# A change to a kernel

A Trainium2 kernel in raw Bass. Each change is traced through the code before it is run; then its result is given, and at the end why.

## The inputs

From the reference program:

~~~python
kernel_name = 'mk_flamingo_gated_d1_seqx_r8_79acd5'
~~~

The reference program's inputs, by name, type and shape:

~~~text
x: float32 [2, 512, 128]
ctx_1024: float32 [2, 154, 128]
g_xattn: float32 [1]
g_ffn: float32 [1]
L0_xattn_Wq: float32 [128, 128]
L0_xattn_Wk: float32 [128, 128]
L0_xattn_Wv: float32 [128, 128]
L0_xattn_Wo: float32 [128, 128]
L0_ffn_Wr: float32 [128, 8]
L0_ffn_W1: float32 [8, 128, 512]
L0_ffn_b1: float32 [8, 512]
L0_ffn_W2: float32 [8, 512, 128]
L0_ffn_b2: float32 [8, 128]
~~~

## The kernel

This version passes the check below. Parts that the changes do not touch are left out, as marked.

~~~python
from contextlib import ExitStack
import concourse.bass as bass
from concourse import mybir
F32 = mybir.dt.float32
F32R = mybir.dt.float32r
BF16 = mybir.dt.bfloat16
F16 = mybir.dt.float16
U32 = mybir.dt.uint32
ALU = mybir.AluOpType
ACT = mybir.ActivationFunctionType
AX = mybir.AxisListType
P = 128
B, S, D = 2, 512, 128
C = 154
H, HD = 16, 8
T = B * S
NT = T // P
QT = S // P
# ... lines 19 to 21 left out
E, F = 8, 512
FC = F // P
TOPK = 2
CAP = max(1, int(T * 1.25 / E))
SLOTS = TOPK * CAP
ST = -(-SLOTS // P)
STORED = E - 2
PLACES = (E * SLOTS // P + 1) * P
LAST = SLOTS - (ST - 1) * P
ROW = 132
SCALE = float(HD) ** -0.5
# ... lines 33 to 38 stand in the diff
SPLIT_FIRST = 4
ON_CHIP = 2
PICKED = 3
PRODUCTS = ((0, 0), (0, 1), (1, 0))
# ... lines 43 to 46 left out
def build(nc, x, ctxT, gx, gf, wqT, wkT, wvT, woT, wr, w1, b1T, w2, b2T, out):
    with ExitStack() as stack:
# ... lines 49 to 52 left out
        def sem(name):
            return stack.enter_context(nc.semaphore(name))
        slots = nc.dram_tensor("slots", (PLACES, ROW), F32, kind="Internal").ap()
        results = nc.dram_tensor("results", (TOPK * T, D), F32, kind="Internal").ap()
        X = sb("X", [P, NT, D])
        CT = sb("CT", [P, B, P + 4 * 32])
        WKQ = sb("WKQ", [P, 2 * D])
        WK, WQ = WKQ[:, 0:D], WKQ[:, D:2 * D]
        WV, WO = (sb(n, [P, D]) for n in ("WV", "WO"))
# ... lines 62 to 67 left out
        zeros = sb("zeros", [P, D])
        slot0 = sb("slot0", [P, ROW])
        identf = sb("identf", [P, P])
        identb = sb("identb", [P, P], BF16)
# ... lines 72 to 79 left out
        upto = sb("upto", [P, P], BF16)
        ones = sb("ones", [P, P], BF16)
# ... lines 82 to 111 left out
        p0 = p0_all[:, :].rearrange("p (t j q) -> p t j q", t=2, j=4)
# ... lines 113 to 120 left out
        attn = sb("attn", [P, QT, 2, 4 * 2 * HD])
        attnT = CT[:, :, :].rearrange("p b k -> p (b k)")
        gate = sb("gate", [P, 2])
        x1 = X
# ... lines 125 to 129 left out
        WOR = sb("WOR", [P, E])
        gated = WKQ[:, 0:D + E]
        std = sb("std", [P, NT])
        given = sb("given", [P, NT, E])
        logits = sb("logits", [P, NT, E])
        best = sb("best", [P, NT, E])
        best_at = sb("best_at", [P, NT, E], U32)
        onehot = sb("onehot", [P, NT, TOPK, E], BF16)
# ... lines 138 to 194 left out
        av = psum("av", [P, 512])
        turn = [psum(f"turn{n}", [P, 512]) for n in range(2)]
        x_in = [sem(f"x_in{b}") for b in range(B)]
        ctx_in, ctx_rep, wk_in, wv_in, wq_in, wo_in, small_in = (
            sem(n) for n in ("ctx_in", "ctx_rep", "wk_in", "wv_in", "wq_in", "wo_in", "small_in"))
# ... lines 200 to 202 left out
        consts1, consts2, consts3 = sem("consts1"), sem("consts2"), sem("consts3")
        laid = sem("laid")
        vec_step = sem("vec_step")
        var_ready, rstd_ready, xn_ready = sem("var_ready"), sem("rstd_ready"), sem("xn_ready")
# ... lines 207 to 209 left out
        kT_split, kTr_first, kTr_ready, k_ready = sem("kT_split"), sem("kTr_first"), sem("kTr_ready"), sem("k_ready")
        xnT_ps, xnT_ready, q_ps, q_high, q_ready = (
            sem(n) for n in ("xnT_ps", "xnT_ready", "q_ps", "q_high", "q_ready"))
# ... lines 213 to 219 stand in the diff
        cleared, zeroed = sem("cleared"), sem("zeroed")
        gate_ready = sem("gate_ready")
        rows_ready = sem("rows_ready")
        onehot_ready, slot_ready = sem("onehot_ready"), sem("slot_ready")
        centre_ready, router_ready, gated_ready = sem("centre_ready"), sem("router_ready"), sem("gated_ready")
# ... lines 225 to 230 stand in the diff
        sel_ready, rows_high, rows_split = sem("sel_ready"), sem("rows_high"), sem("rows_split")
        xs_in = [sem(f"xs_in{e}") for e in range(E)]
        xsT_high = sem("xsT_high")
# ... lines 234 to 240 left out
        choice_in = [[sem(f"choice_in{k}{h}") for h in range(2)] for k in range(TOPK)]
        fin_ready, stored = sem("fin_ready"), sem("stored")
        x_d = x.rearrange("(n p) d -> p n d", p=P)
        out_d = out.rearrange("(n p) d -> p n d", p=P)
        res_d = results.rearrange("(g p n) d -> p g n d", g=TOPK, p=P)
# ... lines 246 to 254 stand in the diff
        maxima_first = maxima_todo[:shares[0]]
        FIRST_HEADS = 6
        def maxima_beside(g, n):
            todo = maxima_todo[sum(shares[:g + 1]):sum(shares[:g + 2])]
            cut = (0, 1, 2, 3, 4, 5, None) if g else (0, 1, 2, 4, 5, 6, None)
            return todo[cut[n]:cut[n + 1]]
        FOLD = (3, 5, 7)
        turns = shares[0] * ["maximum"] + [("pack", 0)]
        for g in range(NG + 1):
# ... lines 264 to 273 stand in the diff
            h, c = divmod(t - QT, 2)
            return sc[:, 1 + h, c * (D + E):c * (D + E) + D]
        def last_logits(t):
# ... lines 277 to 283 stand in the diff
            sp.dma_start(X[:, 0:QT, :], x_d[:, 0:QT, :]).then_inc(x_in[0], 16)
            sp.dma_start(CT[:, :, 0:C], ctxT[:, :, 0:C]).then_inc(ctx_in, 16)
            sp.dma_start(CT[:, :, C:CP], ctxT[:, :, 0:CP - C]).then_inc(ctx_in, 16)
            sp.dma_start(X[:, QT:NT, :], x_d[:, QT:NT, :]).then_inc(x_in[1], 16)
            sp.dma_start(WV[:, :], wvT).then_inc(wv_in, 16)
            sp.wait_ge(zero_ready, 1)
            sp.dma_start(slots.rearrange("(p n) r -> p n r", p=P),
                         slot0[:, :].unsqueeze(1).to_broadcast([P, PLACES // P, ROW])).then_inc(laid, 16)
            def clear_table(g):
                sp.dma_start(res_d[:, g], zeros[:, :].unsqueeze(1).to_broadcast([P, NT, D])).then_inc(laid, 16)
            for g in range(TOPK):
# ... lines 295 to 299 left out
            sp.dma_start(WO[:, :], woT).then_inc(wo_in, 16)
            sp.dma_start(B2[:, :], b2T).then_inc(wo_in, 16)
            for e in range(E):
                if 2 <= e < SPLIT_FIRST:
                    sp.wait_ge(w_split, e - 1)
                if e == SPLIT_FIRST:
                    sp.wait_ge(pv_done, NG - 1)
                if e == SPLIT_FIRST + 2:
                    sp.wait_ge(pv_done, NG)
                sp.dma_start(w1_whole(e), w1[e]).then_inc(w_in[e], 16)
                sp.dma_start(w2_whole(e), w2[e].rearrange("(c p) d -> p c d", p=P)).then_inc(w_in[e], 16)
            sp.wait_ge(sent, 16 * NT * TOPK)
# ... lines 312 to 326 left out
        def _(pool):
# ... lines 328 to 349 left out
            def packing(dst, part_of):
                for pair, part in enumerate(part_of):
                    m = dst[:, part, :, :, pair, :]
                    last = pool.affine_select(out=m, in_=m, compare_op=ALU.not_equal, fill=1.0, base=0,
# ... lines 354 to 403 left out
            pool.memset(upto[:, :], 1.0).then_inc(upto_cleared, 1)
# ... lines 405 to 421 left out
            pool.iota(rows[:, :, D], pattern=[[1, NT]], base=0, channel_multiplier=NT,
                      allow_small_or_imprecise_dtypes=True).then_inc(consts3, 1)
            def split_weights(n):
# ... lines 425 to 428 left out
                last = pool.tensor_tensor(part[:, 1], w, part[:, 0], ALU.subtract)
                if n % 2:
                    last.then_inc(w_split, 1)
            def later_keys(g):
                pool.wait_ge(sc_free, 3 * g + 2)
                m = p0[:, g % 2, :, 0:P]
                pool.affine_select(out=m, in_=m, compare_op=ALU.is_ge, fill=0.0, base=0,
                                   pattern=[[0, 4], [1, P]], channel_multiplier=-1).then_inc(masked, 1)
            def send(k, t, choices=range(TOPK)):
                pool.wait_ge(slot_ready, k + 1)
                pool.wait_ge(ediff_ready, k + 1)
                pool.wait_ge(rows_ready, 1 if k == 0 else 2 + t - QT)
                for c in (TOPK * t + n for n in choices):
                    nc.gpsimd.indirect_dma_start(
# ... lines 443 to 450 stand in the diff
                    split_weights(2 * g)
                    split_weights(2 * g + 1)
                if g == SPLIT_FIRST:
                    pool.wait_ge(pool_step, steps[0])
                    pool.iota(token_row, pattern=[[1, NT], [NT, P]], base=0, channel_multiplier=0,
# ... lines 456 to 466 stand in the diff
                pool.wait_ge(index_ready, 1 if e <= ON_CHIP else 2)
                pool.wait_ge(y_ready, e + 1)
                for n in range(ST):
                    m = P if n < ST - 1 else LAST
                    nc.gpsimd.indirect_dma_start(
                        out=results, out_offset=bass.IndirectOffsetOnAxis(ap=result_of[0:m, e, n:n + 1], axis=0),
                        in_=y[0:m, e % 2, n, :], in_offset=None,
                        bounds_check=TOPK * T - 1, oob_is_err=False).then_inc(back[e % 2], 16)
        @block.scalar
        def _(act):
# ... lines 477 to 484 left out
            act.activation(kT[:, :, :], sc1[:, 0:B * CP], ACT.Copy).then_inc(kT_ready, 1)
            def turned_rows(b):
                act.wait_ge(xnT_ps, b + 1)
                act.activation(xnT[:, b, :], sc[:, b, :], ACT.Copy).then_inc(xnT_ready, 1)
            def high_queries(b):
                act.wait_ge(q_ps, b + 1)
                act.activation(qT[:, 0, b, :], (sc[:, 2, :], sc1[:, :])[b], ACT.Copy).then_inc(q_high, 1)
# ... lines 492 to 498 left out
            def place_values():
                act.wait_ge(kv_ps, 2)
                act.wait_ge(zeroed, 1)
                act.activation(v0[:, :, :, 0:HD],
                               av[:, 0:B * D].rearrange("p (b h d) -> p b h d", b=B, h=H),
                               ACT.Copy).then_inc(v_ready, 1)
                for j in range(4):
                    q = slice(32 * j, 32 * j + C1)
                    last_keys = av[q, B * D:2 * B * D].rearrange("p (b j i d) -> p b j i d", b=B, j=4, i=4)
                    act.activation(v1[q, :, :, j, 0:HD], last_keys[:, :, j], ACT.Copy).then_inc(v_ready, 1)
# ... lines 509 to 511 left out
            def pack(g):
                act.wait_ge(q_packed_ps, g + 1)
                act.activation(q_pack[:, g % 4, g // 4, :], turn[turns.index(("pack", g)) % 2][:, :],
                               ACT.Copy).then_inc(q_packed, 1)
# ... lines 516 to 518 left out
            act.activation(gate[:, :], G[:, :], ACT.Tanh).then_inc(gate_ready, 1)
            def high_weights(e):
                act.wait_ge(w_in[e], 32)
                act.activation(w1_part[:, e, 0], w1_whole(e), ACT.Copy)
                act.activation(w2_part(e)[:, 0], w2_whole(e), ACT.Copy).then_inc(w_high, 1)
            def copy_values(pair):
                act.wait_ge(pv_done, 2 * pair + 2)
                if pair >= 2:
                    act.wait_ge(turn_full, fold_use(pair - 2))
                pieces = 1 if pair < NG // 2 - 1 else 2
                for n in range(pieces):
                    q = slice(S // pieces * n, S // pieces * (n + 1))
                    act.activation(oT[:, pair % 2, q], av[:, q], ACT.Copy).then_inc(oT_ready, 1)
            def exp_of_difference(k):
                tiles = slice(*blocks[k])
                act.wait_ge(diff_ready, k + 1)
                act.wait_ge(consts3, 2)
                act.activation(rows[:, tiles, D + 1], diff[:, tiles], ACT.Exp).then_inc(ediff_ready, 1)
            for g in range(NG):
# ... lines 538 to 540 left out
                for pair in range(2):
                    heads = slice(2 * pair, 2 * pair + 2)
                    act.wait_ge(sc_full, 3 * g + pair + 1)
                    act.activation(p0[:, t, heads, :], sc[:, heads, :], ACT.Exp,
# ... lines 545 to 556 stand in the diff
                act.activation(attnT[:, q], TURNED[h][:, q], ACT.Copy).then_inc(attnT_ready, 1)
            def normalised(tiles):
                act.wait_ge(shift_ready, 1)
                for t in range(*tiles):
                    act.activation(rows[:, t, 0:D], last_x1(t), ACT.Identity, bias=shift[:, t:t + 1],
                                   scale=rstd[:, t:t + 1]).then_inc(rows_ready, 1)
            def high_of_rows(t0, t1):
                tiles = slice(t0, t1)
                act.wait_ge(rows_ready, 1 + max(0, t1 - QT))
                act.activation(rows_part[:, 0, tiles, :], rows[:, tiles, 0:D], ACT.Copy).then_inc(rows_high, 1)
            def keep_residual(h):
                act.wait_ge(x1_ps, h + 1)
                act.activation(x1[:, slice(*HALVES[h]), :], sc[:, 1 + h, 0:2 * (D + E)].rearrange(
                    "p (t c) -> p t c", t=2)[:, :, 0:D], ACT.Copy).then_inc(x1_copied, 1)
# ... lines 571 to 580 left out
            def high_rows(e):
# ... lines 582 to 584 left out
                act.activation(xsT[:, e % 2, 0, :], gathered(e), ACT.Copy).then_inc(xsT_high, 1)
# ... lines 586 to 592 left out
            act.wait_ge(wo_in, 32)
# ... lines 594 to 626 left out
            for h in range(2):
                act.wait_ge(sum_ps, h + 1)
                act.activation(sumT[:, h, :], turn[h][:, :], ACT.Copy).then_inc(sum_copied, 1)
        @block.tensor
        def _(pe):
            uses, full = [0], [0]
            occupied = [None, None]
            def bank(reader=None):
                n = uses[0] % 2
                uses[0] += 1
                if occupied[n]:
                    pe.wait_ge(*occupied[n])
                if reader is None:
                    full[0] += 1
                    reader = (turn_free, full[0])
                occupied[n] = reader
                return turn[n]
            def fill(ps, n):
# ... lines 645 to 655 stand in the diff
                          zeros[:, :].unsqueeze(1).to_broadcast([P, n, P]), start=True, stop=True,
                          skip_group_check=True)
            pe.wait_ge(ctx_in, 32)
            pe.wait_ge(wk_in, 16)
# ... lines 660 to 689 left out
            use_of = {}
            def maxima(todo):
                for b, qt, h0, nh, keys in todo:
                    ps = bank()
                    use_of["maxima", 4 * b + h0 // 4] = full[0]
                    if h0 % 4 + nh > 4:
                        use_of["maxima", 4 * b + h0 // 4 + 1] = full[0]
                    o = ps[:, 0:nh * keys].rearrange("p (h k) -> p h k", h=nh)
                    mm = pe.matmul(o, qT[:, 0, b, qt * P:qt * P + P], kTr[:, b, h0:h0 + nh, 0:keys],
                                   start=True, stop=(qt >= 2), skip_group_check=True)
                    if qt == 0:
                        mm = pe.matmul(o, identb[:, :], mask_q[:, 0:nh, :], start=False, stop=True,
                                       skip_group_check=True)
                    if qt == 1:
                        mm = pe.matmul(o[:, :, P:C], identb[:, :], mask_q[:, 0:nh, 0:C1], start=False,
                                       stop=True, skip_group_check=True)
                    mm.then_inc(turn_full, 1)
# ... lines 707 to 716 left out
            def scores(g):
                b, i = divmod(g, 4)
                pe.wait_ge(q_packed, g + 1)
                if g:
                    pe.wait_ge(sc_free, 3 * g - 1)
                for j in range(4):
                    q = slice(32 * j, 32 * j + 32)
                    mm = pe.matmul(sc[:, j, :], k_pack[q, i, b, 0:P], q_pack[q, i, b, :], start=True, stop=True,
                                   skip_group_check=True)
                    if j % 2:
                        mm.then_inc(sc_full, 1)
            def last_scores(g):
                b, i = divmod(g, 4)
                if g:
                    pe.wait_ge(sc_free, 3 * g)
                pe.matmul(sc1[:, 0:Q1], k1[:, b, i].rearrange("p j k -> p (j k)"), q_pack[:, i, b, P:S],
                          start=True, stop=False, skip_group_check=True)
                pe.matmul(sc1[:, 0:32], identb[:, :], mask_k1[:, :], start=False, stop=True,
                          skip_group_check=True).then_inc(sc_full, 1)
            def values(g):
                b, i = divmod(g, 4)
# ... lines 738 to 744 stand in the diff
                              v0[:, b].rearrange("p h d -> p (h d)")[:, at:at + VW], p0[:, g % 2, j, :],
                              start=(g % 2 == 0), stop=False, skip_group_check=True)
            def last_values(g):
                b, i = divmod(g, 4)
                at = 4 * VW * i - HD * (i % 2)
                pe.matmul(av[:, P:S], v1[:, b].rearrange("p i j d -> p (i j d)")[:, at:at + 4 * VW], p1[:, g % 2, :],
                          start=False, stop=True, skip_group_check=True).then_inc(pv_done, 1)
            def fold_parts(pair):
                pe.wait_ge(oT_ready, pair + 1)
                ps = bank()
                for t in range(QT):
# ... lines 756 to 808 stand in the diff
                    pe.wait_ge(wo_in, 32)
                    pe.wait_ge(small_in, 64)
                    pe.wait_ge(centre_ready, 1)
                    pe.transpose(ps[:, 0:D], WO[:, :], identf[:, :])
                    mm = pe.matmul(ps[:, D:D + E], centre[:, :], WR[:, :], start=True, stop=True,
                                   skip_group_check=True)
                else:
                    pe.wait_ge(router_ready, 1)
                    for t in range(QT):
                        mm = pe.matmul(ps[:, t * E:t * E + E], xnT[:, part, t * P:t * P + P], WRC, start=(t == 0),
                                       stop=True, skip_group_check=True)
                    if part == 0:
                        mm = pe.matmul(ps[:, QT * E:QT * E + E], WOT, WRC, start=False, stop=True,
                                       skip_group_check=True)
                mm.then_inc(turn_full, 1)
            def pack(g):
# ... lines 825 to 827 left out
                pe.wait_ge(turn_free, use_of["maxima", g])
                pack_maxima(i, ps).then_inc(q_packed_ps, 1)
            def project_values():
# ... lines 831 to 833 left out
                for b in range(B):
                    pe.matmul(av[:, b * D:b * D + D], CT[:, b, 0:P], WV[:, :], start=(b == 0), stop=True,
                              skip_group_check=True)
# ... lines 837 to 859 left out
            pe.wait_ge(consts3, 1)
            for g in range(NG + 1):
# ... lines 862 to 865 left out
                maxima(maxima_beside(g, 0))
                if g < NG:
                    scores(g)
                maxima(maxima_beside(g, 1))
# ... lines 870 to 872 left out
                if g < NG:
                    last_scores(g)
                if g in FOLD:
                    fold_parts(FOLD.index(g))
# ... lines 877 to 890 stand in the diff
                    values(g - 1)
                maxima(maxima_beside(g, 4))
                if 1 <= g <= NG:
                    last_values(g - 1)
# ... lines 895 to 903 stand in the diff
                ps = gathered(e)
                pe.wait_ge(sel_ready, SELECTED[e, k])
                if k == 0:
                    pe.wait_ge(sc_free, 3 * NG)
                    pe.wait_ge(oT_ready, NG // 2 + 1)
                if e == ON_CHIP:
                    pe.wait_ge(turn_free, full[0])
                for part, ready in enumerate((rows_high, rows_split)):
                    for t in range(*blocks[k]):
# ... lines 913 to 926 left out
            def add_rows(h):
                tiles = slice(*HALVES[h])
                o = sc[:, 1 + h, 0:2 * (D + E)].rearrange("p (t c) -> p t c", t=2)
                pe.wait_ge(router_ready, 3)
                pe.matmul(o[:, :, 0:D], identf[:, :], X[:, tiles, :], start=True, stop=False, skip_group_check=True)
                pe.matmul(o[:, :, D:D + E], identf[:, :], given[:, tiles, :], start=False, stop=False,
                          skip_group_check=True)
            def fold_half(h):
                pe.wait_ge(oT_ready, NG // 2 + h)
# ... lines 936 to 944 left out
            def add_attention(h):
                pe.wait_ge(attnT_ready, h + 1)
                pe.wait_ge(gated_ready, 1)
                for c in range(2):
                    q = (2 * h + c) * P
                    mm = pe.matmul(sc[:, 1 + h, c * (D + E):(c + 1) * (D + E)], attnT[:, q:q + P], gated,
                                   start=False, stop=True, skip_group_check=True)
                mm.then_inc(x1_ps, 1)
            pe.wait_ge(sc_free, 3 * NG)
# ... lines 954 to 958 left out
            turn_attention(1)
            for h in range(2):
                add_attention(h)
# ... lines 962 to 968 stand in the diff
                pe.wait_ge(xs_in[e], 16)
                if e < ON_CHIP + 2:
                    pe.wait_ge(turn_free, full[0])
                else:
                    pe.wait_ge(xsT_ready, e - 1)
                for n in range(ST):
                    m = P if n < ST - 1 else LAST
                    mm = pe.transpose(ps[:, n * P:n * P + m], xs[0:m, e, n, 0:D], identf[0:m, 0:m])
# ... lines 977 to 1059 left out
        def _(dve):
            steps, uses, banks, norms = [0], [0], [0], [0]
# ... lines 1062 to 1065 left out
            def bank():
                uses[0] += 1
                dve.wait_ge(turn_full, uses[0])
                banks[0] += 1
                return turn[(banks[0] - 1) % 2]
            def pass_bank():
                banks[0] += 1
            def statistics(tiles, src):
                for t in range(*tiles):
                    last = dve.bn_stats(stats[:, t, :], src[:, t, :])
                step(last)
                for t in range(*tiles):
                    last = dve.bn_aggr(mean_var[:, t, :], stats[:, t, :])
                step(last)
                v = mean_var[:, slice(*tiles), 1]
                dve.tensor_scalar(v, v, EPS, None, ALU.add).then_inc(var_ready, 1)
            def layernorm(tiles, src, dst, ready):
                norms[0] += 1
                dve.wait_ge(rstd_ready, norms[0])
                for t in range(*tiles):
                    last = dve.tensor_scalar(dst[:, t, 0:D], src[:, t, :], mean_var[:, t, 0:1],
                                             rstd[:, t:t + 1], ALU.subtract, ALU.mult)
                last.then_inc(ready, 1)
            def maxima(todo):
                for b, qt, h0, nh, keys in todo:
                    ps = bank()
                    dve.tensor_reduce(top[:, qt, h0:h0 + nh, 3 * HD],
                                      ps[:, 0:nh * keys].rearrange("p (h k) -> p h k", h=nh),
                                      AX.X, ALU.max).then_inc(turn_free, 1)
            def normalise(pair):
                ps = bank()[:, :].rearrange("p (n d) -> p n d", d=VW)
                step(dve.reciprocal(inv[:, pair], ps[:, :, 2 * HD:2 * HD + 2]))
                dve.tensor_tensor(attn[:, :, pair % 2].rearrange("p t (j r d) -> p t j r d", j=4, r=2),
                                  ps[:, :, 0:2 * HD].rearrange("p (t j) (r d) -> p t j r d", t=QT, r=2),
# ... lines 1100 to 1110 stand in the diff
                    dve.tensor_copy(wo_wr[:, :], ps[:, 0:D + E]).then_inc(turn_free, 1)
                    dve.wait_ge(turn_free, uses[0])
                else:
                    tiles = slice(QT * part, QT * part + QT)
                    if part == 0:
                        dve.tensor_copy(WOR[:, :], ps[:, QT * E:QT * E + E])
                    dve.tensor_tensor(given[:, tiles, :], ps[:, 0:QT * E].rearrange("p (t e) -> p t e", e=E),
                                      std[:, tiles].unsqueeze(2).to_broadcast([P, QT, E]),
# ... lines 1119 to 1141 stand in the diff
                    last = dve.max(best[:, t, :], logits[:, t, :])
                return last
            def largest_at(k):
                for t in range(*blocks[k]):
                    last = dve.max_index(best_at[:, t, :], best[:, t, :], logits[:, t, :])
                return last
            def mark(k):
                t0, t1 = blocks[k]
                n = t1 - t0
                dve.wait_ge(consts3, 2)
                dve.tensor_tensor(onehot[:, t0:t1],
                                  expert_no[:, :].unsqueeze(1).unsqueeze(2).to_broadcast([P, n, TOPK, E]),
                                  best_at[:, t0:t1, 0:TOPK].unsqueeze(3).to_broadcast([P, n, TOPK, E]),
                                  ALU.is_equal).then_inc(onehot_ready, 1)
                dve.tensor_tensor(diff[:, t0:t1], best[:, t0:t1, 1], best[:, t0:t1, 0], ALU.subtract)
            def places_of_experts(k):
                t0, t1 = blocks[k]
                n = t1 - t0
                cols = slice(TOPK * t0, TOPK * t1)
                dve.wait_ge(onehot_ready, k + 1)
                step(dve.tensor_tensor(picked[:, cols, :].rearrange("p (t k) e -> p t (k e)", k=TOPK),
                                       onehot[:, t0:t1].rearrange("p t k e -> p t (k e)"),
                                       base[:, :, :].rearrange("p k e -> p (k e)").unsqueeze(1)
# ... lines 1165 to 1171 stand in the diff
                places_of_experts(k)
            def normalise_half(h):
                n = slice(8 * h, 8 * h + 8)
                ps = FOLDED[h].rearrange("p (n d) -> p n d", d=VW)[:, n]
                dve.wait_ge(fold_ps, h + 1)
                step(dve.reciprocal(inv[:, 3, n], ps[:, :, 2 * HD:2 * HD + 2]))
                dve.tensor_tensor(attn[:, 2 * h:2 * h + 2, 1].rearrange("p t (j r d) -> p t j r d", j=4, r=2),
                                  ps[:, :, 0:2 * HD].rearrange("p (t j) (r d) -> p t j r d", t=2, r=2),
                                  inv[:, 3, n].rearrange("p (t j) r -> p t j r", t=2).unsqueeze(4)
                                  .to_broadcast([P, 2, 4, 2, HD]),
                                  ALU.mult).then_inc(attn_ready, 1)
            def choose_last():
                tiles = range(*blocks[1])
                for h, pair in enumerate(HALVES):
# ... lines 1186 to 1188 left out
                    for t in range(*pair):
                        last = dve.max(best[:, t, :], last_logits(t))
                step(last)
                for t in tiles:
                    last = dve.bn_aggr(mean_var[:, t, :], stats[:, t, :])
                step(last)
                v = mean_var[:, slice(*blocks[1]), 1]
                dve.tensor_scalar(v, v, EPS, None, ALU.add).then_inc(var_ready, 1)
                for t in tiles:
                    last = dve.max_index(best_at[:, t, :], best[:, t, :], last_logits(t))
# ... lines 1199 to 1201 left out
            def select_rows(k, e, first=0, last_one=QT, done=True):
                dve.wait_ge(slot_ready, k + 1)
                t0 = blocks[k][0] + first
                t1 = blocks[k][0] + last_one
# ... lines 1206 to 1210 left out
                last = dve.tensor_tensor(part.rearrange("p t (c s) -> p t c s", c=TOPK),
# ... lines 1212 to 1222 left out
            def scale_difference(k):
                tiles = slice(*blocks[k])
                dve.tensor_tensor(diff[:, tiles], diff[:, tiles], rstd[:, tiles], ALU.mult).then_inc(diff_ready, 1)
            def place(k):
                t0, t1 = blocks[k]
                cols = slice(TOPK * t0, TOPK * t1)
                ps = bank()
                dve.tensor_tensor(picked[:, cols, :],
                                  ps[:, 0:(t1 - t0) * TOPK * E].rearrange("p (c e) -> p c e", e=E),
                                  onehot[:, t0:t1].rearrange("p t k e -> p (t k) e"),
                                  ALU.mult).then_inc(turn_free, 1)
                dve.wait_ge(turn_free, uses[0])
                step(dve.tensor_reduce(rank[:, cols], picked[:, cols, :], AX.X, ALU.add))
                dve.tensor_scalar(over[:, cols], rank[:, cols], float(CAP), FAR, ALU.is_gt, ALU.mult)
                step(dve.tensor_tensor(first[:, cols], first[:, cols], rank[:, cols], ALU.add))
                dve.tensor_tensor(slot_f[:, cols], first[:, cols], over[:, cols], ALU.add)
                dve.tensor_tensor(slot_of[:, cols], first[:, cols], over[:, cols],
                                  ALU.add).then_inc(slot_ready, 1)
# ... lines 1241 to 1248 left out
            dve.tensor_reduce(minus_one[:, :], minus_raw[:, :, :], AX.XY, ALU.add).then_inc(minus_ready, 1)
# ... lines 1250 to 1252 left out
            dve.tensor_tensor(kTr[:, 0, 0:FIRST_HEADS],
                              kT_part[:, 0, 0, 0:C].unsqueeze(1).to_broadcast([P, FIRST_HEADS, C]),
                              head_mask[:, :, :].rearrange("p i j -> p (i j)")[:, 0:FIRST_HEADS].unsqueeze(2)
                              .to_broadcast([P, FIRST_HEADS, C]), ALU.mult).then_inc(kTr_first, 1)
            layernorm((QT, NT), X, xn, xn_ready)
# ... lines 1258 to 1260 left out
                                  ALU.subtract).then_inc(q_ready, 1)
            low_queries(0)
            dve.wait_ge(zeroed, 2)
# ... lines 1264 to 1298 stand in the diff
                    dve.wait_ge(rstd_ready, 2)
                    dve.tensor_tensor(std[:, :], mean_var[:, :, 1], rstd[:, :], ALU.mult)
                    dve.tensor_scalar(centre[:, :], identf[:, :], -1.0 / D, None, ALU.add).then_inc(centre_ready, 1)
                    dve.wait_ge(centre_ready, 1)
                if g in ROUTER:
                    router(ROUTER[g])
                if g == SPLIT_FIRST:
                    dve.wait_ge(gate_ready, 1)
                    dve.tensor_scalar(gated[:, 0:D], WO[:, :], gate[:, 0:1], None, ALU.mult)
                    dve.tensor_scalar(gated[:, D:D + E], WOR[:, :], gate[:, 0:1], None,
                                      ALU.mult).then_inc(gated_ready, 1)
# ... lines 1310 to 1313 left out
            dve.wait_ge(rstd_ready, 4)
            last_tiles = slice(*blocks[1])
            dve.scalar_tensor_tensor(shift[:, last_tiles], mean_var[:, last_tiles, 0], -1.0, rstd[:, last_tiles],
                                     ALU.mult, ALU.mult).then_inc(shift_ready, 1)
# ... lines 1318 to 1322 left out
            def results_and_weights(batch):
# ... lines 1324 to 1327 left out
                dve.tensor_tensor(result_of[:, batch, :], xs[:, batch, :, D], table_row[:, batch, :],
                                  ALU.add).then_inc(index_ready, 1)
# ... lines 1330 to 1333 left out
                dve.scalar_tensor_tensor(slot_weight[:, batch, :], share[:, 1, batch, :], gate[:, 1:2],
                                         share[:, 2, batch, :], ALU.mult, ALU.mult).then_inc(weights_ready, 1)
# ... lines 1336 to 1462 left out
~~~

## The check

Each version is built for the chip and then run in the instruction-level simulator with its race detector on. The run must end, and the outputs must be finite and agree with the reference within bounds. A version can fail by a data race, a semaphore race, a deadlock, NaN or inf, wrong values, a read of memory that it has not written, or a refusal by the build. The simulator fills memory that was never written with NaN and refuses most reads of bytes that still belong to an earlier tile.

## Change 1, to the kernel above

~~~diff
--- before.py
+++ after.py
@@ -33,6 +33,7 @@
 NEG = -1e30
 EPS = 1e-5
 FAR = 8192.0
+FINITE = 3e38
 NG = 4 * B
 VW = 32
 ONES_AT = (2 * HD, HD + 1)
@@ -213,7 +214,7 @@
         turn_full, turn_free = sem("turn_full"), sem("turn_free")
         pack_ready = sem("pack_ready")
         sc_full, sc_free, pv_done = sem("sc_full"), sem("sc_free"), sem("pv_done")
-        masked = sem("masked")
+        masked, last_masked = sem("masked"), sem("last_masked")
         oT_ready = sem("oT_ready")
         w_high, w_split, w_late_split = sem("w_high"), sem("w_split"), sem("w_late_split")
         upto_cleared = sem("upto_cleared")
@@ -225,6 +226,7 @@
         fold_ps, attn_ready, attnT_ps, attnT_ready = (
             sem(n) for n in ("fold_ps", "attn_ready", "attnT_ps", "attnT_ready"))
         x1_ps, x1_copied = sem("x1_ps"), sem("x1_copied")
+        first_turned_ps, first_turned = sem("first_turned_ps"), sem("first_turned")
         diff_ready, ediff_ready = sem("diff_ready"), sem("ediff_ready")
         sent = sem("sent")
         shift_ready = sem("shift_ready")
@@ -246,9 +248,8 @@
         NPIECES = 4
         blocks = ((0, QT), (QT, NT))
         HALVES = ((QT, QT + 2), (QT + 2, NT))
-        BESIDE = [(5, 0, 0), (6, 0, 2)]
-        BEHIND = [(5, 0, 1), (6, 0, 3)]
-        ROUTER = {2: "weights", 3: 0, 5: 1}
+        FIRST_TURNED, FIRST_PLACED = 5, 6
+        ROUTER = {2: "weights", 3: 0, 4: 1}
         maxima_todo = [(b, qt, *h) for b in range(B) for i in range(4) for qt in range(QT)
                        for h in groups_of_heads(qt) if h[0] // 4 == i]
         shares = (7, 8, 6, 6, 6, 5, 5, 1)
@@ -264,10 +265,12 @@
             turns += ["maximum" for n in (0, 1) for _ in maxima_beside(g, n)]
             turns += [("fold", FOLD.index(g))] if g in FOLD else []
             turns += ["maximum" for _ in maxima_beside(g, 2)]
-            turns += ["after" for when, _, _ in BESIDE if when == g]
+            turns += [("turned", 0)] if g == FIRST_TURNED else []
             turns += [("pack", g + 1)] if g + 1 < NG else []
-            turns += ["maximum" for n in (3, 4, 5) for _ in maxima_beside(g, n)]
-            turns += ["after" for when, _, _ in BEHIND if when == g]
+            turns += ["maximum" for _ in maxima_beside(g, 3)]
+            turns += ["added", "added"] if g == FIRST_TURNED else []
+            turns += ["placed"] if g == FIRST_PLACED else []
+            turns += ["maximum" for n in (4, 5) for _ in maxima_beside(g, n)]
             turns += ["router"] if g in ROUTER else []
         FOLDED, TURNED = (sc[:, 3, :], sc1[:, :]), (sc[:, 0, :], av[:, :])
         def last_x1(t):
@@ -277,7 +280,7 @@
             h, c = divmod(t - QT, 2)
             return sc[:, 1 + h, c * (D + E) + D:(c + 1) * (D + E)]
         def fold_use(pair):
-            return sum(t[0] != "pack" for t in turns[:turns.index(("fold", pair)) + 1])
+            return sum(t[0] not in ("pack", "turned") for t in turns[:turns.index(("fold", pair)) + 1])
         block = stack.enter_context(nc.Block())
         @block.sync
         def _(sp):
@@ -443,8 +446,8 @@
                         out=slots, out_offset=bass.IndirectOffsetOnAxis(ap=slot_of[:, c:c + 1], axis=0),
                         in_=rows[:, t, :], in_offset=None,
                         bounds_check=E * SLOTS - 1, oob_is_err=False).then_inc(sent, 16)
-            for g in range(NG):
-                if g == NG - 1:
+            for g in range(NG - 1):
+                if g == FIRST_PLACED:
                     root(blocks[0], 3)
                 later_keys(g)
                 if g < SPLIT_FIRST:
@@ -456,11 +459,9 @@
                               allow_small_or_imprecise_dtypes=True).then_inc(token_ready, 1)
             pool.wait_ge(laid, 16 * (1 + TOPK))
             pool.wait_ge(consts3, 2)
-            for t in range(QT // 2):
+            for t in range(QT):
                 send(0, t)
             root(blocks[1], 4)
-            for t in range(QT // 2, QT):
-                send(0, t)
             for t in range(QT, NT):
                 send(1, t)
             for e in range(STORED):
@@ -545,12 +546,15 @@
                                    scale=SCALE).then_inc(sc_free, 1)
                 act.wait_ge(sc_full, 3 * g + 3)
                 act.activation(p1[:, t, :], sc1[:, 0:Q1], ACT.Exp, scale=SCALE).then_inc(sc_free, 1)
+                if g == FIRST_TURNED:
+                    act.wait_ge(first_turned_ps, 1)
+                    act.activation(attnT, turn[turns.index(("turned", 0)) % 2][:, :], ACT.Copy).then_inc(first_turned, 1)
+                if g == FIRST_PLACED:
+                    exp_of_difference(0)
                 if g + 1 < NG:
                     pack(g + 1)
                 if g >= 2 and g % 2 == 0:
                     copy_values(g // 2 - 1)
-                if g == NG - 1:
-                    exp_of_difference(0)
             def copy_attention(h):
                 q = slice(2 * P * h, 2 * P * (h + 1))
                 act.wait_ge(attnT_ps, h + 1)
@@ -645,11 +649,6 @@
                 for _ in range(n):
                     pe.matmul(ps, identb[:, :], mask_q[:, :, :].rearrange("p h k -> p (h k)"), start=True, stop=True,
                               skip_group_check=True)
-            def add_zeros(ps, n):
-                for _ in range(n):
-                    pe.matmul(ps.rearrange("p (n d) -> p n d", n=2), identb[:, :],
-                              zeros[:, :].bitcast(BF16).unsqueeze(1).to_broadcast([P, 2, 2 * P]), start=False,
-                              stop=False, skip_group_check=True)
             pe.wait_ge(zero_ready, 1)
             for n in (4, 4, 2):
                 pe.matmul(sc[:, 3, 0:n * P].rearrange("p (n d) -> p n d", n=n), zeros[:, :],
@@ -738,7 +737,7 @@
                 if g and g % 2 == 0:
                     pe.wait_ge(oT_ready, g // 2)
                 pe.wait_ge(sc_free, 3 * g + 3)
-                pe.wait_ge(masked, g + 1)
+                pe.wait_ge(*((masked, g + 1) if g < NG - 1 else (last_masked, 1)))
                 for j in range(4):
                     at = VW * (4 * j + i) - HD * (i % 2)
                     pe.matmul(av[32 * j:32 * j + VW, :],
@@ -756,53 +755,44 @@
                     mm = pe.transpose(ps[:, t * P:t * P + P], oT[:, pair % 2, t * P:t * P + P], identf[:, :])
                 mm.then_inc(turn_full, 1)
                 use_of["fold", pair] = full[0]
-            def post(k, n):
+            def turn_first():
+                pe.wait_ge(turn_free, use_of["fold", 1])
+                ps = bank((first_turned, 1))
+                for t in range(QT):
+                    mm = pe.transpose(ps[:, t * P:t * P + P], attn[:, t].rearrange("p n d -> p (n d)"), identf[:, :])
+                mm.then_inc(first_turned_ps, 1)
+            def project_first(h):
+                pe.wait_ge(first_turned, 1)
+                pe.wait_ge(gated_ready, 1)
+                ps = bank()
+                for c in range(2):
+                    q = (2 * h + c) * P
+                    mm = pe.matmul(ps[:, c * (D + E):(c + 1) * (D + E)], attnT[:, q:q + P], gated, start=(c == 0),
+                                   stop=True, skip_group_check=True)
+                mm.then_inc(turn_full, 1)
+            def count(k):
                 tiles = range(*blocks[k])
                 here = range(len(tiles))
-                if n == 0:
-                    pe.wait_ge(turn_free, use_of["fold", tiles[0] // QT * 2 + 1])
-                    ps = bank()
-                    for c, t in zip(here, tiles):
-                        mm = pe.transpose(ps[:, c * P:c * P + P],
-                                          attn[:, t % QT].rearrange("p n d -> p (n d)"), identf[:, :])
-                if n == 1:
-                    pe.wait_ge(turn_free, use_of[0, k])
-                    pe.wait_ge(router_ready, 2 + k)
-                    ps = bank()
-                    for c, t in zip(here, tiles):
-                        q = t % QT * P
-                        mm = pe.matmul(ps[:, c * E:c * E + E], attnT[:, q:q + P], WOR[:, :],
-                                       start=(c == 0), stop=True, skip_group_check=True)
-                if n == 2:
-                    pe.wait_ge(turn_free, use_of[0, k])
-                    pe.wait_ge(wo_in, 32)
-                    ps = bank()
-                    for c, t in zip(here, tiles):
-                        q = t % QT * P
-                        mm = pe.matmul(ps[:, c * D:c * D + D], attnT[:, q:q + P], WO[:, :],
-                                       start=(c == 0), stop=True, skip_group_check=True)
-                if n == 3:
-                    pe.wait_ge(consts3, 2)
-                    ps = bank()
-                    w = TOPK * E
-                    behind = range(tiles[0])
-                    for u in behind:
-                        pe.matmul(ps[:, 0:len(tiles) * w].rearrange("p (t c) -> p t c", c=w), ones[:, :],
-                                  onehot[:, u].rearrange("p k e -> p (k e)").unsqueeze(1)
-                                  .to_broadcast([P, len(tiles), w]), start=(u == 0), stop=False,
-                                  skip_group_check=True)
-                    pe.wait_ge(onehot_ready, k + 1)
-                    mm = pe.matmul(ps[:, 0:len(tiles) * w], upto[:, :],
-                                   onehot[:, slice(*blocks[k])].rearrange("p t k e -> p (t k e)"),
-                                   start=not behind, stop=False, skip_group_check=True)
-                    for c, u in zip(here, tiles[:-1]):
-                        later = len(tiles) - 1 - c
-                        mm = pe.matmul(ps[:, (c + 1) * w:len(tiles) * w].rearrange("p (t c) -> p t c", c=w),
-                                       ones[:, :], onehot[:, u].rearrange("p k e -> p (k e)").unsqueeze(1)
-                                       .to_broadcast([P, later, w]), start=False, stop=True,
-                                       skip_group_check=True)
+                pe.wait_ge(consts3, 2)
+                ps = bank()
+                w = TOPK * E
+                behind = range(tiles[0])
+                for u in behind:
+                    pe.matmul(ps[:, 0:len(tiles) * w].rearrange("p (t c) -> p t c", c=w), ones[:, :],
+                              onehot[:, u].rearrange("p k e -> p (k e)").unsqueeze(1)
+                              .to_broadcast([P, len(tiles), w]), start=(u == 0), stop=False,
+                              skip_group_check=True)
+                pe.wait_ge(onehot_ready, k + 1)
+                mm = pe.matmul(ps[:, 0:len(tiles) * w], upto[:, :],
+                               onehot[:, slice(*blocks[k])].rearrange("p t k e -> p (t k e)"),
+                               start=not behind, stop=False, skip_group_check=True)
+                for c, u in zip(here, tiles[:-1]):
+                    later = len(tiles) - 1 - c
+                    mm = pe.matmul(ps[:, (c + 1) * w:len(tiles) * w].rearrange("p (t c) -> p t c", c=w),
+                                   ones[:, :], onehot[:, u].rearrange("p k e -> p (k e)").unsqueeze(1)
+                                   .to_broadcast([P, later, w]), start=False, stop=True,
+                                   skip_group_check=True)
                 mm.then_inc(turn_full, 1)
-                use_of[n, k] = full[0]
             def router(part):
                 ps = bank()
                 if part == "weights":
@@ -877,14 +867,16 @@
                 maxima(maxima_beside(g, 2))
                 if g == 5:
                     fill(av[:, :], 3)
-                if g == 6:
-                    add_zeros(av[:, :], 4)
-                for when, k, n in BESIDE:
-                    if when == g:
-                        post(k, n)
+                if g == FIRST_TURNED:
+                    turn_first()
                 if g + 1 < NG:
                     pack(g + 1)
                 maxima(maxima_beside(g, 3))
+                if g == FIRST_TURNED:
+                    for h in range(2):
+                        project_first(h)
+                if g == FIRST_PLACED:
+                    count(0)
                 if g == 1:
                     pe.wait_ge(v_ready, 5)
                 if 1 <= g <= NG:
@@ -895,9 +887,6 @@
                 maxima(maxima_beside(g, 5))
                 if g == 3:
                     pe.wait_ge(k_ready, 2)
-                for when, k, n in BEHIND:
-                    if when == g:
-                        post(k, n)
                 if g in ROUTER:
                     router(ROUTER[g])
             def gather_on_chip(e, k):
@@ -962,7 +951,7 @@
             gather_on_chip(0, 0)
             gather_on_chip(1, 0)
             fill(sc[:, 3, :], 4)
-            post(1, 3)
+            count(1)
             fill(sc[:, 0, :], 8)
             def gather(e):
                 ps = turn[e % 2]
@@ -1100,11 +1089,6 @@
                                   inv[:, pair].rearrange("p (t j) r -> p t j r", t=QT).unsqueeze(4)
                                   .to_broadcast([P, QT, 4, 2, HD]),
                                   ALU.mult).then_inc(turn_free, 1)
-            def copy_turned(dst, k):
-                t0, t1 = blocks[k]
-                ps = bank()
-                dve.tensor_copy(dst[:, t0 % QT * P:t0 % QT * P + (t1 - t0) * P],
-                                ps[:, 0:(t1 - t0) * P]).then_inc(turn_free, 1)
             def router(part):
                 ps = bank()
                 if part == "weights":
@@ -1119,23 +1103,12 @@
                                       ALU.mult).then_inc(turn_free, 1)
                     dve.wait_ge(turn_free, uses[0])
                 dve.sem_inc(router_ready, 1)
-            def add_attention(k):
-                tiles = slice(*blocks[k])
-                ps = bank()
-                dve.scalar_tensor_tensor(x1[:, tiles, :].rearrange("p t d -> p (t d)"),
-                                         ps[:, 0:(tiles.stop - tiles.start) * D], gate[:, 0:1],
-                                         X[:, tiles, :].rearrange("p t d -> p (t d)"),
-                                         ALU.mult, ALU.add).then_inc(turn_free, 1)
-            def residual(k):
-                add_attention(k)
-                dve.wait_ge(turn_free, uses[0])
-                statistics(blocks[k], x1)
-            def row_logits(k):
-                t0, t1 = blocks[k]
-                ps = bank()
-                dve.wait_ge(gate_ready, 1)
-                dve.scalar_tensor_tensor(logits[:, t0:t1, :], ps[:, 0:(t1 - t0) * E].rearrange("p (t e) -> p t e", e=E),
-                                         gate[:, 0:1], given[:, t0:t1, :], ALU.mult, ALU.add).then_inc(turn_free, 1)
+            def add_first(h):
+                tiles = slice(2 * h, 2 * h + 2)
+                ps = bank()[:, 0:2 * (D + E)].rearrange("p (t c) -> p t c", t=2)
+                dve.tensor_tensor(x1[:, tiles, :], ps[:, :, 0:D], X[:, tiles, :], ALU.add)
+                dve.tensor_tensor(logits[:, tiles, :], ps[:, :, D:D + E], given[:, tiles, :],
+                                  ALU.add).then_inc(turn_free, 1)
                 dve.wait_ge(turn_free, uses[0])
             def largest(k):
                 for t in range(*blocks[k]):
@@ -1165,7 +1138,6 @@
                                        .to_broadcast([P, n, TOPK * E]), ALU.mult))
                 step(dve.tensor_reduce(first[:, cols], picked[:, cols, :], AX.X, ALU.add))
             def choose(k):
-                row_logits(k)
                 step(largest(k))
                 step(largest_at(k))
                 mark(k)
@@ -1264,35 +1236,41 @@
             maxima(maxima_first)
             pass_bank()
             low_queries(1)
-            def after(k, n):
-                if n == 0:
-                    copy_turned(attnT, k)
-                if n == 1:
-                    choose(k)
-                if n == 2:
-                    residual(k)
-                if n == 3:
-                    place(k)
+            def last_later_keys():
+                g = NG - 1
+                for pair in range(2):
+                    heads = slice(2 * pair, 2 * pair + 2)
+                    m = p0[:, g % 2, heads, 0:P]
+                    dve.wait_ge(sc_free, 3 * g + pair + 1)
+                    last = dve.scalar_tensor_tensor(m, m, FINITE, upto[:, :].unsqueeze(1).to_broadcast([P, 2, P]),
+                                                    ALU.min, ALU.mult)
+                last.then_inc(last_masked, 1)
             for g in range(NG + 1):
                 maxima(maxima_beside(g, 0))
                 maxima(maxima_beside(g, 1))
                 if g in FOLD:
                     normalise(FOLD.index(g))
                 maxima(maxima_beside(g, 2))
-                for when, k, n in BESIDE:
-                    if when == g:
-                        after(k, n)
+                if g == FIRST_TURNED:
+                    pass_bank()
                 if g + 1 < NG:
                     pass_bank()
-                for n in (3, 4, 5):
-                    maxima(maxima_beside(g, n))
-                for when, k, n in BEHIND:
-                    if when == g:
-                        after(k, n)
-                if g == NG - 2:
+                maxima(maxima_beside(g, 3))
+                if g == FIRST_TURNED:
+                    for h in range(2):
+                        add_first(h)
+                    statistics(blocks[0], x1)
+                maxima(maxima_beside(g, 4))
+                maxima(maxima_beside(g, 5))
+                if g == FIRST_TURNED:
+                    choose(0)
+                if g == FIRST_PLACED:
+                    dve.wait_ge(rstd_ready, 3)
+                    scale_difference(0)
                     layernorm(blocks[0], x1, rows, rows_ready)
-                    scale_difference(0)
+                    place(0)
                 if g == NG - 1:
+                    last_later_keys()
                     select_rows(0, 0)
                     low_of_rows(0, *blocks[0])
                 if g == 1:
~~~

### Trace

1. Hunks in order.
 - `FINITE = 3e38` is added.
 - New semaphores: `last_masked`, `first_turned_ps`, `first_turned`.
 - `BESIDE`/`BEHIND` become `FIRST_TURNED, FIRST_PLACED = 5, 6`. Router part 1 moves from g=5 to g=4.
 - `turns` gains "turned" before the pack, two "added" after maxima 3, and "placed" at g=6. `fold_use` skips "turned".
 - Pool: the loop ends at g=6, `root(blocks[0], 3)` moves to g=6, and all `send(0, t)` precede root 4.
 - ACT: copies the turned bank to `attnT` at g=5. `exp_of_difference(0)` moves to g=6.
 - PE: `add_zeros` is removed, `values(7)` waits on `last_masked`, and `post` becomes `turn_first`, `project_first`, `count`.
 - DVE: `copy_turned`, `add_attention`, `residual` and `row_logits` go. `add_first` and `last_later_keys` (p0, upto) come.

2. Do the three lists of bank uses agree? `shares` gives maxima_beside(g) 8, 6, 6, 6, 5, 5, 1, 0 entries for g=0..7. At g=5 the five entries fall to n=0..4, one each; at g=6 the one entry is n=0.
 PE at g=5: max0, max1, fold1, max2, turned, pack6, max3, added, added, max4. `turns` has the same order.
 DVE at g=5: max0, max1, normalise, max2, `pass_bank` twice, max3, `add_first` twice, max4. Equal.

3. At g=6 PE calls `count(0)` before maxima 4 and 5, but DVE calls `place(0)` after them. Is that a swap? Both slices are empty at g=6, so each side has max0, pack7, placed. At g=7 both have fold 2 only. Router part 1 is the last use at g=4 on all sides.

4. Counts. `turn_first` passes `bank((first_turned, 1))`, so `full[0]` does not rise, and its transposes increment `first_turned_ps`, not `turn_full`. DVE `pass_bank` leaves `uses[0]` alone. `fold_use` excludes "turned", which matches. The old extra uses were four posts and three routers; the new ones are turned, two added, placed and three routers, again seven, so later parity of `turn` holds.

5. Bank reuse around g=5. The turned bank was last fold 1's, and `pe.wait_ge(turn_free, use_of["fold", 1])` frees it. Max3 takes the turned bank next and waits `first_turned` 1 through `occupied`. The first projection takes pack6's bank, whose reader setup is left out but precedes the change. The second takes max3's, and max4 waits for `add_first(0)`. No PSUM bank is read and written at once.

6. `project_first` writes columns 0:136 and 136:272, inside one bank. The first matmul has `start=True`; the second has start false onto columns whose bits are clear. The Trainium skill's PSUM page says such a write overwrites, so nothing stale is added. `gated` is waited for, and written at g=4 from WO and WOR times gate; the sum with `given` equals the old gate*(attn WOR)+given.

7. `attnT` lies over CT. Could ACT overwrite CT while something reads it? ACT waits `first_turned_ps` 1. The TensorE page says matmuls complete in program order, so all earlier PE reads of CT are done, and `use_of["fold", 1]` places DVE's earlier work before it too. Later, `copy_attention` writes attnT behind `attnT_ps`, after both projections on PE. `attn` itself is next written by `normalise(2)`, behind a later `turn_full`.

8. `add_first`: both tensor_tensor operations have one PSUM and one SBUF input, legal on VectorE. X tiles 0..3 are rewritten in place; the printed PE reader `add_rows` reads tiles 4..7. The increment sits on the second instruction, and VectorE is a strict FIFO, so `dve.wait_ge(turn_free, uses[0])` covers x1 and logits before `statistics` and `choose(0)`. `given` part 0 was made on DVE at g=3, and router waited for it.

9. Deadlock at g=5. ACT waits for the transposes after its exps of g=5; PE issues `last_scores(5)` before `turn_first`. `turn_first` needs `normalise(1)`, whose fold needs `oT_ready` 2 from ACT at g=4. Then max3 needs ACT's copy, and pack6 needs earlier maxima. No cycle.

10. Deadlock at g=6. ACT waits `diff_ready` 1. DVE first does max0 of g=6, then needs `rstd_ready` 3, hence pool's `root(blocks[0], 3)`, hence `var_ready` 3 from `statistics` at DVE g=5. Pool reaches it after `later_keys(5)`, which needs `sc_free` 17 from ACT g=5. PE reaches max0 of g=6 after DVE's g=5 banks and before `scores(6)`. None of these needs ACT's later work. ACT then does pack 7 and `copy_values(2)` with `pv_done` 6. PE's `values(5)` needs masked 6, given by pool g=5. `count(0)` needs `onehot_ready` 1 from DVE g=5. `place(0)` follows. The chain closes.

11. Norm numbering: `layernorm` is called the third time, so it waits `rstd_ready` 3, which root 3 supplies. `diff` was written in `mark(0)`, and the `step` waits after it order the in-place scale. ACT writes `rows[..., D+1]` while DVE writes columns 0:D: disjoint. `send(0, t)` waits slot, ediff and rows. `rows_ready` 1 can only be DVE's, because ACT's increments need `shift_ready`, which follows `rstd_ready` 4. Root 4 waits for no result of the later sends.

12. `last_later_keys`, g=7: p0 half 1, heads 0:2 after `sc_free` 22 and heads 2:4 after 23, which are ACT's two exps for that group. `values(7)` at PE iteration 8 waits `last_masked` 1, on the second of two in-order operations. Pool now gives masked up to 7, and `values(6)` asks for 7. No masked wait is left unmet.

13. Is the mask right? Pool kept column minus partition >= 0. `upto` is the stationary operand of a running count, so its entry [k, m] must be 1 for k before m, and `rank > CAP` as the overflow test fits a count that includes the row itself. So columns >= partition, diagonal included, as needed. The lines that shape upto are left out; this rests on its use.

14. Who orders upto before DVE reads it? `mark(0)` waits `consts3` 2, the same wait PE makes before using upto. An exp that overflowed to inf is cut by min to 3e38, which fits fp32 and bf16, then times 0 gives 0 and not NaN. The dtype of p0 is left out. Operand order matches the printed `scalar_tensor_tensor` for shift: out, in0, scalar, in1. Both SBUF inputs start at partition 0, so the quadrant hazard on the VectorE page does not arise.

15. Removed `add_zeros` added zeros to av, without effect on the value. The removed `use_of[n, k]` entries have no printed reader left; `use_of["fold", 1]` and the maxima entries remain.

16. Router part 1 at g=4: it waits `router_ready` 1; std was made at g=1. DVE finishes it before writing `gated`. `add_rows` still needs 3.

17. Weighing: the riskiest new access is the DVE mask on p0 with `upto`, closed by the two `sc_free` waits, `consts3` 2 and `last_masked`. Next is the pairing of `count(0)` with `place(0)`, closed by the empty slices at g=6. No fault was found; the remaining doubt is aliasing in left-out lines. The forecast is that it passes.

Verdict before the run: it passes the check (chance of passing: 85 in 100).

### Result

The version passed the check. It also gave the right result on a Trainium2 chip.

## Why change 1 passed

A near version failed with a semaphore race:

~~~text
SemaphoreRace: DVE (I-1930) increments semaphore 150:masked from 7 to 8 and is not ordered after PE (I-1152)'s wait for it >= 7, which can be met by Pool (I-286) (incremented it to 7) and also by this update: on hardware the wait may pass after either.
~~~

From that version to this one:

~~~diff
--- before.py
+++ after.py
@@ -215,5 +215,5 @@
         pack_ready = sem("pack_ready")
         sc_full, sc_free, pv_done = sem("sc_full"), sem("sc_free"), sem("pv_done")
-        masked = sem("masked")
+        masked, last_masked = sem("masked"), sem("last_masked")
         oT_ready = sem("oT_ready")
         w_high, w_split, w_late_split = sem("w_high"), sem("w_split"), sem("w_late_split")
@@ -738,5 +738,5 @@
                     pe.wait_ge(oT_ready, g // 2)
                 pe.wait_ge(sc_free, 3 * g + 3)
-                pe.wait_ge(masked, g + 1)
+                pe.wait_ge(*((masked, g + 1) if g < NG - 1 else (last_masked, 1)))
                 for j in range(4):
                     at = VW * (4 * j + i) - HD * (i % 2)
@@ -1245,5 +1245,5 @@
                     last = dve.scalar_tensor_tensor(m, m, FINITE, upto[:, :].unsqueeze(1).to_broadcast([P, 2, P]),
                                                     ALU.min, ALU.mult)
-                last.then_inc(masked, 1)
+                last.then_inc(last_masked, 1)
             for g in range(NG + 1):
                 maxima(maxima_beside(g, 0))
~~~

The change could most easily have broken where it hands the last group's key mask from Pool to DVE. Pool's loop is now `range(NG - 1)`, so `later_keys` raises `masked` seven times, and `values(6)` waits for 7. DVE masks group 7 after `sc_free` 22 and 23, from ACT's exponentials of `scores(7)`. PE issues `scores(7)` before `values(6)`, so DVE may finish before PE reaches that wait, and no printed line makes it follow Pool's seventh increment.

In the near version DVE also raised `masked`. Its message names exactly this: PE's wait for 7 "can be met by Pool (I-286)" and also by DVE's I-1930. With Pool late, DVE's increment could take the count from 6 to 7 and release `values(6)` onto `p0[:, 0]`, still unmasked (not run).

The passing version ends DVE's work with `last.then_inc(last_masked, 1)`, and `values(7)` takes `(last_masked, 1)`. Now `masked` has one writer, Pool, and `last_masked` has one writer, DVE. The deciding rule, that a wait must not be one that different unordered increments can meet, comes from the check and the message. Before the change Pool raised `masked` for all eight groups, in order.

The trace in hindsight. Step 12 decided it: `sc_free` 22 and 23, Pool's seven increments and `values(6)` asking for 7 all recount. It tested only that the waits are met, and did not ask why DVE needs its own semaphore, which is the risk the near version shows. Step 13 inferred the contents of `upto` from its use, step 14 left the dtype of `p0` open, and step 11 relied on the unprinted body of `root` and an unprinted earlier `layernorm` call. The pass in the simulator and the right result on the chip leave no sign of trouble from these or from the aliasing doubt in step 17.

To carry over. When part of a counted job moves to another engine, check whether the new engine's increment of the same semaphore can come before an earlier wait that the first engine's increment was meant to satisfy; if nothing orders it after that wait or after the first engine's increments that the wait counts, look for a separate semaphore.
